# Rework of the tail of the cross-attention kernel: the last two batches and last three token tiles across all five engines, with a reordered DVE turn

A Trainium2 kernel in raw Bass, reviewed for correctness before it was run.

## The reference

~~~python
import numpy as np
import jax
import jax.numpy as jnp
def _softmax(x, axis=-1):
    return jax.nn.softmax(x, axis=axis)
def _gelu(x):
    return jax.nn.gelu(x, approximate=True)
def _silu(x):
    return jax.nn.silu(x)
def _sigmoid(x):
    return jax.nn.sigmoid(x)
def _layernorm(x, axis=-1, eps=1e-05):
    m = jnp.mean(x, axis=axis, keepdims=True)
    v = jnp.var(x, axis=axis, keepdims=True)
    return (x - m) / jnp.sqrt(v + eps)
def _scatter_add(tgt, idx, src, axis=0):
    return tgt.at[idx].add(src)
def _segment_sum(src, seg, n):
    return jax.ops.segment_sum(src, seg, n)
kernel_name = 'mk_xattn_seq_d1_seqx_r2_7e8176'
def setup_inputs(seed: int=0):
    np.random.seed(seed)
    _w = jnp.asarray
    def _rec_inputs():
        import jax
        import jax.numpy as jnp
        _rk = jax.random.key(seed)
        x = -0.000125 + 0.9999 * jax.random.normal(jax.random.fold_in(_rk, 1), (16, 100, 512), jnp.float32)
        _lenS = 100 - jax.random.randint(jax.random.fold_in(_rk, 7), (16,), 0, max(1, 100 // 4) + 1, jnp.int32)
        _lenS2 = 722 - jax.random.randint(jax.random.fold_in(_rk, 8), (16,), 0, max(1, 722 // 4) + 1, jnp.int32)
        _ctx_512P = jax.random.normal(jax.random.fold_in(_rk, 11), (16, 16, 256), jnp.float32)
        _ctx_512c = jax.random.dirichlet(jax.random.fold_in(_rk, 511), 0.3 * jnp.ones((16,), jnp.float32), (16, 722))
        _ctx_512t = jnp.einsum('bsk,bkd->bsd', _ctx_512c, _ctx_512P)
        _ctx_512t = _ctx_512t * jax.lax.rsqrt(jnp.mean(jnp.square(_ctx_512t)) + 1e-12) * 0.953939
        ctx_512 = 0.000227908 + 0.99994 * (_ctx_512t + 0.3 * jax.random.normal(jax.random.fold_in(_rk, 611), (16, 722, 256), jnp.float32))
        return (x, ctx_512)
    x, ctx_512 = _rec_inputs()
    def _L0_xattn_setup():
        import jax, jax.numpy as jnp
        import numpy as np
        B, T, E = (8, 2048, 512)
        M, L = (128, 256)
        EPS = 1e-06
        key = jax.random.key(seed)
        ks = jax.random.split(key, 5)
        return {'emb': jax.random.normal(ks[0], (B, T, E), dtype=jnp.float32), 'latent': jax.random.normal(ks[1], (B, M, L), dtype=jnp.float32), 'Wq': jax.random.normal(ks[2], (E, E), dtype=jnp.float32) * (1.0 / np.sqrt(E)), 'bq': jnp.zeros((E,), dtype=jnp.float32), 'Wk': jax.random.normal(ks[3], (L, E), dtype=jnp.float32) * (1.0 / np.sqrt(L)), 'bk': jnp.zeros((E,), dtype=jnp.float32), 'Wv': jax.random.normal(ks[4], (L, E), dtype=jnp.float32) * (1.0 / np.sqrt(L)), 'bv': jnp.zeros((E,), dtype=jnp.float32), 'gamma': jnp.ones((E,), dtype=jnp.float32), 'beta': jnp.zeros((E,), dtype=jnp.float32)}
    _L0_xattn_all = _L0_xattn_setup()
    _L0_xattn_in = {k: v for k, v in _L0_xattn_all.items() if k in ('Wq', 'bq', 'Wk', 'bk', 'Wv', 'bv', 'gamma', 'beta')}
    del _L0_xattn_all
    return {'x': x, 'ctx_512': ctx_512, 'L0_xattn_Wq': _L0_xattn_in['Wq'], 'L0_xattn_bq': _L0_xattn_in['bq'], 'L0_xattn_Wk': _L0_xattn_in['Wk'], 'L0_xattn_bk': _L0_xattn_in['bk'], 'L0_xattn_Wv': _L0_xattn_in['Wv'], 'L0_xattn_bv': _L0_xattn_in['bv'], 'L0_xattn_gamma': _L0_xattn_in['gamma'], 'L0_xattn_beta': _L0_xattn_in['beta']}
def reference(x, ctx_512, L0_xattn_Wq, L0_xattn_bq, L0_xattn_Wk, L0_xattn_bk, L0_xattn_Wv, L0_xattn_bv, L0_xattn_gamma, L0_xattn_beta):
    import jax
    import jax.numpy as jnp
    def _L0_xattn_ref(emb, latent, Wq, bq, Wk, bk, Wv, bv, gamma, beta):
        import jax, jax.numpy as jnp
        import numpy as np
        B, T, E = (8, 2048, 512)
        M, L = (128, 256)
        EPS = 1e-06
        q = jnp.einsum('bte,ef->btf', emb, Wq) + bq
        k = jnp.einsum('bml,le->bme', latent, Wk) + bk
        v = jnp.einsum('bml,le->bme', latent, Wv) + bv
        scale = 1.0 / jnp.sqrt(jnp.asarray(E, dtype=q.dtype))
        w = jnp.einsum('bte,bme->btm', q, k) * scale
        w = jax.nn.softmax(w, axis=1)
        pred = jnp.einsum('btm,bme->bte', w, v)
        x = pred + emb
        mu = jnp.mean(x, axis=-1, keepdims=True)
        var = jnp.var(x, axis=-1, keepdims=True)
        return (x - mu) * jax.lax.rsqrt(var + EPS) * gamma + beta
    x = _L0_xattn_ref(x, ctx_512, L0_xattn_Wq, L0_xattn_bq, L0_xattn_Wk, L0_xattn_bk, L0_xattn_Wv, L0_xattn_bv, L0_xattn_gamma, L0_xattn_beta)
    return x
_drawn_inputs = setup_inputs
def setup_inputs(seed=0):
    import zlib
    import numpy as np
    out = dict(_drawn_inputs(seed))
    spreads = {'L0_xattn_bq': (0.0, 0.1),
     'L0_xattn_bk': (0.0, 0.1),
     'L0_xattn_bv': (0.0, 0.1),
     'L0_xattn_gamma': (1.0, 0.2),
     'L0_xattn_beta': (0.0, 0.1)}
    factors = {}
    for name, (base, spread) in spreads.items():
        noise = np.random.default_rng([zlib.crc32(name.encode()), seed]).standard_normal(out[name].shape)
        drawn = base * np.exp(spread * noise) if base else spread * noise
        out[name] = jnp.asarray(drawn.astype(out[name].dtype))
    for name, factor in factors.items():
        out[name] = (out[name] * factor).astype(out[name].dtype)
    return out
~~~

## The kernel before

This version passed the check below.

Parts that the change does not touch are left out, as marked.

~~~python
from contextlib import ExitStack
import concourse.bass as bass
from concourse import mybir
ALU = mybir.AluOpType
ACT = mybir.ActivationFunctionType
AX = mybir.AxisListType
F32 = mybir.dt.float32
F32R = mybir.dt.float32r
P = 128
EPS = 1e-6
CTX_ROWS = 722
MC_CHUNKS = 6
def xattn(nc, xT, x, ctxT, ctx, Wqk, Wv, bv, gamma, beta, out):
    B, T, E = x.shape
    L = Wv.shape[0]
    EC, LC = E // P, L // P
    M = CTX_ROWS
    MC = MC_CHUNKS
    MP = -(-M // MC)
    KT = ctxT.shape[2]
    ML = M - (MC - 1) * MP
    HALF = MC // 2
    GB = 4
    NG = B // GB
    GT = GB * T
    NT = -(-B * T // P)
    HEAD = B * T - (NT - 1) * P
    EH = EC // 2
    SCALE = float(E) ** -0.5
    assert HALF * T <= 512 and GT <= 512 and NG % 2 == 0 and B % 2 == 0
    with ExitStack() as stack:
        def sb(name, shape, dt=F32):
            return stack.enter_context(nc.sbuf_tensor(name, shape, dt))
        def ps(name, shape):
            return stack.enter_context(nc.psum_tensor(name, shape, F32))
        def sem(name):
            return stack.enter_context(nc.semaphore(name))
        WARM = 9
# ... lines 39 to 64 left out
        G = sb("G", [P, LC, B * T])
# ... lines 66 to 120 left out
        G_summed = sem("G_summed")
        c_summed = sem("c_summed")
        G_set = sem("G_set")
        c_set = sem("c_set")
        S_done = sem("S_done")
        S_read = sem("S_read")
        negmax_set = sem("negmax_set")
        exp_done = sem("exp_done")
        rall_set = sem("rall_set")
        rinv_set = sem("rinv_set")
        prob_set = sem("prob_set")
        probsum_set = sem("probsum_set")
        U_done = sem("U_done")
        Uhi_set = sem("Uhi_set")
        Ulo_set = sem("Ulo_set")
        last_U_done = sem("last_U_done")
        last_Uhi_set = sem("last_Uhi_set")
        last_Ulo_set = sem("last_Ulo_set")
        last_Y_done = sem("last_Y_done")
        last_y_set = sem("last_y_set")
        last_result_set = sem("last_result_set")
        left_scaled_set = sem("left_scaled_set")
        left_result_set = sem("left_result_set")
        right_result_set = sem("right_result_set")
        wsum_done = sem("wsum_done")
        wsum_set = sem("wsum_set")
        bvw_set = sem("bvw_set")
        resid_set = sem("resid_set")
        Y_done = sem("Y_done")
        y_set = sem("y_set")
        stats_set = sem("stats_set")
        meanvar_set = sem("meanvar_set")
        vareps_set = sem("vareps_set")
        rstd_set = sem("rstd_set")
        centred_set = sem("centred_set")
        scaled_set = sem("scaled_set")
        result_set = sem("result_set")
# ... lines 158 to 172 left out
        def tile_from(j):
            return 0 if j == 0 else HEAD + (j - 1) * P
        def tile_rows(j):
            return HEAD if j == 0 else P
        def tokens(j):
            return slice(tile_from(j), tile_from(j) + tile_rows(j))
        def last_batch(j):
            return (tile_from(j) + tile_rows(j) - 1) // T
        def tile_of(b):
            return next((j for j in range(NT) if last_batch(j) == b), None)
        def batch_tokens(b):
            return slice(b * T, (b + 1) * T)
        LAST = NT - 1
        EHALF = E // 2
        halves = [slice(h * EHALF, (h + 1) * EHALF) for h in range(2)]
        last_Y = [ps_Y[:, LAST % 2, 0:EHALF], ps_S[:, 0, 0:EHALF]]
        def rows(c):
            return ML if c == MC - 1 else MP
        def ps_scores(c):
            return ps_S[:, c // HALF, (c % HALF) * T:(c % HALF + 1) * T]
        def split_chunks(ap):
            return ap.rearrange("p (b c t) -> p b c t", b=2, t=T)
        def first_two(b):
            return b < 2
        def each_turn(turn, first):
            for b in range(first, B):
                turn(b, b % 2)
        def exists(b):
            return 0 <= b < B
        def wait_upper_wk(engine, c):
            if c == 0:
                engine.wait_ge(first_wkhi_set, 1)
            else:
                engine.wait_ge(wkhi_set, c)
        block = stack.enter_context(nc.Block())
        @block.sync
        def _(sp):
            for c in range(EC):
                sp.dma_start(wqk[:, c, :], Wqk[c]).then_inc(w_in[c], 16)
            def load_group(g):
                for h in range(2):
                    sp.dma_start(xT_in[:, g, h * EH:(h + 1) * EH, :],
                                 xT[g, h].rearrange("p (c t) -> p c t", t=GT)).then_inc(xT_loaded[g][h], 16)
            def load_ctxT(b, q):
                sp.dma_start(ctxT_in[:, q, 0:LC * M], ctxT[b, :, 0:LC * M]).then_inc(ctxT_loaded[q], 16)
            def load_ctx(b, q):
                sp.dma_start(ctx_in[:, q, :, :], ctx[b].rearrange("p (c l) -> p c l", l=L)).then_inc(ctx_loaded[q], 16)
            def load_x(j):
                sp.dma_start(x_in[0:tile_rows(j), j % 2, :], x_rows[tokens(j), :]).then_inc(x_loaded[j % 2], 16)
            load_group(0)
            load_group(1)
# ... lines 224 to 227 left out
            for there, array in ((bv_rows, bv), (gamma_rows, gamma), (beta_rows, beta)):
                sp.dma_start(there[:, :], array.partition_broadcast(P)).then_inc(rows_in, 16)
            load_ctx(0, 0)
            sp.dma_start(wv_in[:, :, :], Wv.rearrange("(c p) e -> p c e", p=P)).then_inc(wv_loaded, 16)
            load_x(0)
            load_ctx(1, 1)
            load_x(1)
            def next_ctxT(b, q):
                sp.wait_ge(S_done, b - 1)
                load_ctxT(b, q)
            def next_ctx(b, q):
                sp.wait_ge(U_done, b - 1)
                load_ctx(b, q)
            def next_x(j):
                sp.wait_ge(resid_set, j - 1)
                load_x(j)
            next_ctxT(2, 0)
            next_ctxT(3, 1)
            next_ctxT(4, 0)
            next_ctx(2, 0)
            for b in range(3, B + 1):
                if tile_of(b - 1) is not None:
                    next_x(tile_of(b - 1))
                if b + 2 < B:
                    next_ctxT(b + 2, b % 2)
                if b < B:
                    next_ctx(b, b % 2)
            for j in range(NT - 4, NT - 2):
                sp.wait_ge(result_set, j + 1)
                sp.dma_start(out_rows[tokens(j), :], result[0:tile_rows(j), j % 2, :]).then_inc(out_stored[j % 2], 16)
            sp.wait_ge(left_result_set, 1)
            sp.dma_start(out_rows[tokens(LAST - 1), halves[0]], result[:, 1 - LAST % 2, halves[0]]).then_inc(out_stored[1 - LAST % 2], 16)
            sp.wait_ge(right_result_set, 1)
            sp.dma_start(out_rows[tokens(LAST - 1), halves[1]], scaled[:, 1 - LAST % 2, halves[1]]).then_inc(out_stored[1 - LAST % 2], 16)
            sp.wait_ge(last_result_set, 2)
            sp.dma_start(out_rows[tokens(LAST), halves[1]], scaled[:, LAST % 2, halves[1]]).then_inc(out_stored[LAST % 2], 16)
            sp.wait_ge(out_stored[0], 16 * (NT - NT // 2 + 1))
            sp.wait_ge(out_stored[1], 16 * (NT // 2 + 1))
        @block.tensor
        def _(pe):
            banks = [ps_S[:, 0, :], ps_S[:, 1, :], ps_U[:, 0, :], ps_U[:, 1, :]]
            pe.wait_ge(consts_set, 1)
            for _ in range(WARM):
                nc.tensor.matmul(ps_Y[:, 0, 0:P], ones[:, :], ones[:, :], start=True, stop=True)
            for f in range(EC):
                wait_upper_wk(pe, f)
                pe.wait_ge(wqhi_set, f + 1)
                for e in range(EC):
                    nc.tensor.matmul(banks[e][:, 0:L + 2], wq_hi[:, f, e * P:(e + 1) * P], wk_hi[:, f, :],
# ... lines 277 to 282 left out
                for e in range(EC):
                    last = nc.tensor.matmul(banks[e][:, 0:L + 2], wq_lo[:, f, e * P:(e + 1) * P], wk_hi[:, f, :],
                                            start=False, stop=(f == EC - 1))
                    if f == EC - 1:
                        last.then_inc(W_summed, 1)
            def project(g):
                q = g % 2
# ... lines 290 to 296 left out
                for wpart, xpart in ((W_hi, xT_hi), (W_hi, xT_lo), (W_lo, xT_hi)):
                    if xpart is xT_lo:
                        pe.wait_ge(xTlo_set, 2 * (g + 1))
                    for e in range(EC):
                        if g == 0 and xpart is xT_hi:
                            pe.wait_ge(Whi_set if wpart is W_hi else Wlo_set, e + 1)
                        for c in range(LC):
                            last = nc.tensor.matmul(bank[:, c, 0:GT], wpart[:, e, c * P:(c + 1) * P],
                                                    xpart[:, q, e, :], start=(n == 0), stop=(n == 3 * EC - 1))
                        n += 1
                last.then_inc(G_summed, 1)
            def sum_shift(g):
                pe.wait_ge(xuhi_set, g + 1)
# ... lines 310 to 329 left out
            def weighted_ctx(b, q):
# ... lines 331 to 336 left out
                for l in range(LC):
                    for c in range(MC):
                        last = nc.tensor.matmul(ps_U[:, q, l * T:(l + 1) * T],
                                                ctx_in[0:rows(c), q, c, l * P:(l + 1) * P],
                                                prob[0:rows(c), q, c * T:(c + 1) * T], start=(c == 0), stop=(c == MC - 1))
                last.then_inc(U_done, 1)
            def weight_sum(j):
                pe.wait_ge(probsum_set, last_batch(j) + 1)
                if j > 0:
                    pe.wait_ge(wsum_set, j)
                nc.tensor.matmul(ps_w[0:tile_rows(j), 0:1], probsum[0:MP, tokens(j)], ones[0:MP, 0:1],
                                 start=True, stop=True).then_inc(wsum_done, 1)
            def values(j):
                q = j % 2
                pe.wait_ge(Uhi_set, last_batch(j) + 1)
                pe.wait_ge(Ulo_set, last_batch(j) + 1)
                if j >= 2:
                    pe.wait_ge(y_set, j - 1)
                n = 0
                for upart, vpart in ((U_hi, Wv_hi), (U_hi, Wv_lo), (U_lo, Wv_hi)):
                    for l in range(LC):
                        last = nc.tensor.matmul(ps_Y[0:tile_rows(j), q, :], upart[:, l, tokens(j)], vpart[:, l, :],
                                                start=(n == 0), stop=(n == 3 * LC - 1))
                        n += 1
                last.then_inc(Y_done, 1)
            def turn(b, q):
                if exists(b):
                    scores_of(b, q)
# ... lines 365 to 372 left out
            for c in range(LC):
                last = nc.tensor.matmul(ps_w[:, c:c + 1], wkq[:, (EC - 1) % 2, c * P:(c + 1) * P], ones[:, 0:1],
                                        start=True, stop=True)
            last.then_inc(gbias_summed, 1)
            project(1)
            scores_of(0, 0)
            sum_shift(0)
            project(2)
            scores_of(1, 1)
            sum_shift(1)
            project(3)
            sum_shift(2)
            turn(2, 0)
            sum_shift(3)
            pe.wait_ge(Wvhi_set, 1)
            pe.wait_ge(Wvlo_set, 1)
            each_turn(turn, 3)
            weighted_ctx(B - 2, 0)
            weight_sum(NT - 2)
            values(NT - 3)
            values(NT - 2)
            weight_sum(NT - 1)
            pe.wait_ge(ctx_loaded[1], 8 * (B - 2) + 16)
            pe.wait_ge(prob_set, B)
            for l in range(LC):
                pe.wait_ge(Ulo_set, B - 2 if l == 0 else B - 1)
                for c in range(MC):
                    last = nc.tensor.matmul(ps_U[:, 1 - l, l * T:(l + 1) * T],
                                            ctx_in[0:rows(c), 1, c, l * P:(l + 1) * P],
                                            prob[0:rows(c), 1, c * T:(c + 1) * T], start=(c == 0), stop=(c == MC - 1))
                last.then_inc(last_U_done, 1)
            pe.wait_ge(y_set, NT - 2)
            pe.wait_ge(S_read, B)
            for l in range(LC):
                for upart, vpart in ((U_hi, Wv_hi), (U_hi, Wv_lo), (U_lo, Wv_hi)):
                    if upart is U_lo:
                        pe.wait_ge(last_Ulo_set, l + 1)
                    else:
                        pe.wait_ge(last_Uhi_set, l + 1)
                    for h in range(2):
                        done = nc.tensor.matmul(last_Y[h], upart[:, l, tokens(LAST)], vpart[:, l, halves[h]],
                                                start=(l == 0 and upart is U_hi and vpart is Wv_hi),
                                                stop=(l == LC - 1 and upart is U_lo))
                        if l == LC - 1 and upart is U_lo:
                            done.then_inc(last_Y_done, 1)
        @block.scalar
        def _(act):
            def upper_half(g):
                q = g % 2
                if g >= 2:
                    act.wait_ge(G_summed, g - 1)
                for h in range(2):
                    act.wait_ge(xT_loaded[g][h], 16)
                    nc.scalar.activation(xT_hi[:, q, h * EH:(h + 1) * EH, :], xT_in[:, g, h * EH:(h + 1) * EH, :],
                                         ACT.Copy).then_inc(xThi_set, 1)
            def take_group(g):
                bank = ps_Y if g % 2 == 0 else ps_U
                act.wait_ge(G_summed, g + 1)
                for c in range(LC):
                    last = nc.scalar.activation(G[:, c, g * GT:(g + 1) * GT], bank[:, c, 0:GT], ACT.Identity,
                                                bias=g_bias[:, c:c + 1])
                last.then_inc(G_set, 1)
            def upper_shift(g):
                act.wait_ge(xu_step, EC * (g + 1))
                if g >= 2:
                    act.wait_ge(c_summed, g - 1)
                nc.scalar.activation(xu_hi[:, g % 2, :], xu[:, (EC - 1) % 2, :], ACT.Copy).then_inc(xuhi_set, 1)
            def take_shift(g):
                act.wait_ge(c_summed, g + 1)
                nc.scalar.activation(c_rows[:, g * GT:(g + 1) * GT], ps_c[:, 0:GT], ACT.Copy).then_inc(c_set, 1)
            def exponentials(b, q):
                act.wait_ge(negmax_set, b + 1)
                if not first_two(b):
                    act.wait_ge(prob_set, b - 1)
                for c in range(MC):
                    last = nc.scalar.activation(expo[0:MP, q, c * T:(c + 1) * T], scores[0:MP, q, c * T:(c + 1) * T],
                                                ACT.Exp, bias=negmax[0:MP, q, c:c + 1],
                                                accum_out=expsum[0:MP, q, c:c + 1])
                last.then_inc(exp_done, 1)
            def upper_U(b, q):
                act.wait_ge(U_done, b + 1)
                nc.scalar.activation(U_hi[:, :, batch_tokens(b)],
                                     ps_U[:, q, 0:LC * T].rearrange("p (l t) -> p l t", t=T),
                                     ACT.Copy).then_inc(Uhi_set, 1)
            def value_bias(j):
                q, n = j % 2, tile_rows(j)
                act.wait_ge(wsum_done, j + 1)
                nc.scalar.activation(wsum[0:n, q:q + 1], ps_w[0:n, 0:1], ACT.Copy).then_inc(wsum_set, 1)
                act.wait_ge(wsum_set, j + 1)
                if j >= 2:
                    act.wait_ge(resid_set, j - 1)
                nc.scalar.activation(bvw[0:n, q, :], bv_rows[0:n, :], ACT.Copy, scale=wsum[0:n, q:q + 1]).then_inc(bvw_set, 1)
            def scale_rows(j):
                q, n = j % 2, tile_rows(j)
                act.wait_ge(centred_set, j + 1)
                act.wait_ge(rstd_set, j + 1)
                if j >= 2:
# ... lines 470 to 472 left out
            def store(j):
                act.wait_ge(result_set, j + 1)
                act.dma_start(out_rows[tokens(j), :], result[0:tile_rows(j), j % 2, :]).then_inc(out_stored[j % 2], 16)
            def turn(b, q):
                if exists(b - 3):
                    upper_U(b - 3, 1 - q)
# ... lines 479 to 486 left out
            act.wait_ge(consts_set, 1)
            nc.scalar.activation(ones_r[:, :], ones[:, :], ACT.Copy).then_inc(onesr_set, 1)
            for f in range(EC):
                act.wait_ge(w_in[f], 16)
                if f > 0:
                    nc.scalar.activation(wk_hi[:, f, :], wkT[:, f, :], ACT.Copy).then_inc(wkhi_set, 1)
                nc.scalar.activation(wq_hi[:, f, :], wqT[:, f, :], ACT.Copy).then_inc(wqhi_set, 1)
            upper_half(0)
            for e in range(EC):
                act.wait_ge(W_summed, e + 1)
                nc.scalar.activation(W_hi[:, e, :], banks[e][:, 0:L], ACT.Copy, scale=SCALE).then_inc(Whi_set, 1)
            upper_half(1)
            act.wait_ge(gbias_summed, 1)
            nc.scalar.activation(g_bias[:, :], ps_w[:, 0:LC], ACT.Copy, scale=SCALE).then_inc(gbias_set, 1)
            act.wait_ge(gbias_set, 1)
            take_group(0)
# ... lines 503 to 510 left out
            upper_shift(2)
            act.wait_ge(wv_loaded, 16)
            nc.scalar.activation(Wv_hi[:, :, :], wv_in[:, :, :], ACT.Copy).then_inc(Wvhi_set, 1)
            take_shift(1)
            exponentials(1, 1)
            take_group(3)
            take_shift(2)
            upper_shift(3)
            act.wait_ge(rows_in, 48)
            upper_U(0, 0)
            exponentials(2, 0)
            take_shift(3)
            value_bias(0)
            exponentials(3, 1)
            each_turn(turn, 4)
            upper_U(B - 3, 1)
            value_bias(NT - 3)
            scale_rows(NT - 4)
            upper_U(B - 2, 0)
            value_bias(NT - 2)
            value_bias(NT - 1)
            for l in range(LC):
                act.wait_ge(last_U_done, l + 1)
                nc.scalar.activation(U_hi[:, l, batch_tokens(B - 1)], ps_U[:, 1 - l, l * T:(l + 1) * T],
                                     ACT.Copy).then_inc(last_Uhi_set, 1)
                if l == 0:
                    scale_rows(NT - 3)
            act.wait_ge(centred_set, NT - 1)
            act.wait_ge(rstd_set, NT - 1)
            act.wait_ge(result_set, NT - 3)
            nc.scalar.activation(scaled[:, 1 - LAST % 2, halves[0]], centred[:, 1 - LAST % 2, halves[0]], ACT.Copy,
                                 scale=rstd[:, 1 - LAST % 2:2 - LAST % 2]).then_inc(left_scaled_set, 1)
            act.wait_ge(last_result_set, 1)
            act.dma_start(out_rows[tokens(LAST), halves[0]], scaled[:, LAST % 2, halves[0]]).then_inc(out_stored[LAST % 2], 16)
        @block.vector
        def _(dve):
            nc.vector.memset(ones[:, :], 1.0).then_inc(consts_set, 1)
            nc.vector.memset(neg_half[:, :], -0.5).then_inc(consts_set, 1)
            for c in range(EC):
                dve.wait_ge(w_in[c], 16)
                if c == 0:
                    nc.vector.tensor_copy(wk_hi[:, c, :], wkT[:, c, :]).then_inc(first_wkhi_set, 1)
                wait_upper_wk(dve, c)
                nc.vector.tensor_tensor(wk_lo[:, c, :], wkT[:, c, :], wk_hi[:, c, :].bitcast(F32), ALU.subtract).then_inc(wklo_set, 1)
                dve.wait_ge(wqhi_set, c + 1)
                nc.vector.tensor_tensor(wq_lo[:, c, :], wqT[:, c, :], wq_hi[:, c, :].bitcast(F32), ALU.subtract).then_inc(wqlo_set, 1)
            def weigh_by_bq():
                for c in range(EC):
                    if c == 0:
                        nc.vector.tensor_scalar(wkq[:, 0, :], wkT[:, 0, :], bq_col[:, 0:1], None, ALU.mult).then_inc(wkq_step, 1)
                    else:
                        dve.wait_ge(wkq_step, c)
                        nc.vector.scalar_tensor_tensor(wkq[:, c % 2, :], wkT[:, c, :], bq_col[:, c:c + 1],
                                                       wkq[:, (c - 1) % 2, :], ALU.mult, ALU.add).then_inc(wkq_step, 1)
            banks = [ps_S[:, 0, :], ps_S[:, 1, :], ps_U[:, 0, :], ps_U[:, 1, :]]
            def lower_half(g):
# ... lines 567 to 569 left out
                for h in range(2):
                    dve.wait_ge(xThi_set, 2 * g + h + 1)
                    nc.vector.tensor_tensor(xT_lo[:, q, h * EH:(h + 1) * EH, :], xT_in[:, g, h * EH:(h + 1) * EH, :],
                                            xT_hi[:, q, h * EH:(h + 1) * EH, :].bitcast(F32),
                                            ALU.subtract).then_inc(xTlo_set, 1)
            def weigh_by_u(g):
                q = g % 2
                if g >= 1:
                    dve.wait_ge(xulo_set, g)
                nc.vector.tensor_scalar(xu[:, 0, :], xT_in[:, g, 0, :], u_col[:, 0:1], bb_col[:, 0:1],
                                        ALU.mult, ALU.add).then_inc(xu_step, 1)
                for e in range(1, EC):
                    dve.wait_ge(xu_step, EC * g + e)
                    nc.vector.scalar_tensor_tensor(xu[:, e % 2, :], xT_in[:, g, e, :], u_col[:, e:e + 1],
                                                   xu[:, (e - 1) % 2, :], ALU.mult, ALU.add).then_inc(xu_step, 1)
            def lower_shift(g):
                dve.wait_ge(xuhi_set, g + 1)
# ... lines 587 to 590 left out
            def maxima(b, q):
# ... lines 592 to 596 left out
                nc.vector.tensor_tensor(split_chunks(scores[0:MP, q, :]),
                                        ps_S[0:MP, :, 0:HALF * T].rearrange("p b (c t) -> p b c t", t=T),
                                        shift, ALU.add).then_inc(S_read, 1)
                dve.wait_ge(S_read, b + 1)
                nc.vector.tensor_reduce(negmax[0:MP, q, :], scores[0:MP, q, :].rearrange("p (c t) -> p c t", t=T),
                                        AX.X, ALU.max, negate=True).then_inc(negmax_set, 1)
            def normaliser(b, q):
                dve.wait_ge(exp_done, b + 1)
                nc.vector.reciprocal(rall[0:MP, q, :], expsum[0:MP, q, :]).then_inc(rall_set, 1)
                dve.wait_ge(rall_set, b + 1)
                nc.vector.tensor_tensor(rinv[0:MP, q, :], rall[0:MP, q, :], mask[0:MP, :], ALU.mult).then_inc(rinv_set, 1)
            def chunk_sum(b, q):
                dve.wait_ge(prob_set, b + 1)
                nc.vector.tensor_reduce(probsum[0:MP, batch_tokens(b)], prob[0:MP, q, :].rearrange("p (c t) -> p t c", t=T),
                                        AX.X, ALU.add).then_inc(probsum_set, 1)
            def lower_U(b, q):
                dve.wait_ge(Uhi_set, b + 1)
                nc.vector.tensor_tensor(U_lo[:, :, batch_tokens(b)],
                                        ps_U[:, q, 0:LC * T].rearrange("p (l t) -> p l t", t=T),
                                        U_hi[:, :, batch_tokens(b)].bitcast(F32), ALU.subtract).then_inc(Ulo_set, 1)
            def add_residual(j):
                q, n = j % 2, tile_rows(j)
                dve.wait_ge(Y_done, j + 1)
                dve.wait_ge(resid_set, j + 1)
                nc.vector.tensor_tensor(y[0:n, q, :], ps_Y[0:n, q, :], resid[0:n, q, :], ALU.add).then_inc(y_set, 1)
            def row_stats(j):
                q, n = j % 2, tile_rows(j)
                dve.wait_ge(y_set, j + 1)
                nc.vector.bn_stats(stats[0:n, q, :], y[0:n, q, :]).then_inc(stats_set, 1)
                dve.wait_ge(stats_set, j + 1)
            def aggregate(j):
                q, n = j % 2, tile_rows(j)
                nc.vector.bn_aggr(meanvar[0:n, q, :], stats[0:n, q, :]).then_inc(meanvar_set, 1)
                dve.wait_ge(meanvar_set, j + 1)
                if j >= 2:
                    dve.wait_ge(scaled_set, j - 1)
                nc.vector.tensor_scalar(vareps[0:n, q:q + 1], meanvar[0:n, q, 1:2], EPS, None, ALU.add).then_inc(vareps_set, 1)
            def centred_rows(j):
                q, n = j % 2, tile_rows(j)
                nc.vector.scalar_tensor_tensor(centred[0:n, q, :], y[0:n, q, :], meanvar[0:n, q, 0:1], gamma_rows[0:n, :],
                                               ALU.subtract, ALU.mult).then_inc(centred_set, 1)
            def centre(j):
                aggregate(j)
                centred_rows(j)
            def turn(b, q):
                j = tile_of(b - 3)
                normaliser(b - 1, 1 - q)
                if exists(b - 3):
                    lower_U(b - 3, 1 - q)
                maxima(b, q)
                if j is not None:
                    add_residual(j)
                    row_stats(j)
                chunk_sum(b - 1, 1 - q)
                if j is not None:
                    centre(j)
            lower_half(0)
            for e in range(EC):
                dve.wait_ge(Whi_set, e + 1)
                nc.vector.scalar_tensor_tensor(W_lo[:, e, :], banks[e][:, 0:L], SCALE, W_hi[:, e, :].bitcast(F32),
                                               ALU.mult, ALU.subtract).then_inc(Wlo_set, 1)
            for e in range(EC):
                nc.vector.tensor_scalar(u_col[:, e:e + 1], banks[e][:, L:L + 1], SCALE, None, ALU.mult).then_inc(u_set, 1)
            weigh_by_bq()
            lower_half(1)
            dve.wait_ge(wkq_step, EC)
            nc.vector.tensor_scalar(bb_col[:, :], wkq[:, (EC - 1) % 2, L:L + 1], SCALE, None, ALU.mult).then_inc(bb_set, 1)
            dve.wait_ge(bb_set, 1)
            dve.wait_ge(u_set, EC)
            nc.vector.memset(ps_scores(MC - 1), 0.0).then_inc(scores_zeroed, 1)
            weigh_by_u(0)
            lower_shift(0)
# ... lines 669 to 678 left out
            chunk_sum(0, 0)
            lower_shift(2)
            weigh_by_u(3)
            dve.wait_ge(rows_in, 48)
            lower_shift(3)
            normaliser(1, 1)
            maxima(2, 0)
            lower_U(0, 0)
            chunk_sum(1, 1)
            normaliser(2, 0)
            maxima(3, 1)
            add_residual(0)
            row_stats(0)
            chunk_sum(2, 0)
            centre(0)
            each_turn(turn, 4)
            normaliser(B - 1, 1)
            lower_U(B - 3, 1)
            lower_U(B - 2, 0)
            chunk_sum(B - 1, 1)
            add_residual(NT - 3)
            row_stats(NT - 3)
            centre(NT - 3)
            add_residual(NT - 2)
            for l in range(LC):
                dve.wait_ge(last_Uhi_set, l + 1)
                nc.vector.tensor_tensor(U_lo[:, l, batch_tokens(B - 1)], ps_U[:, 1 - l, l * T:(l + 1) * T],
                                        U_hi[:, l, batch_tokens(B - 1)].bitcast(F32),
                                        ALU.subtract).then_inc(last_Ulo_set, 1)
                if l == 0:
                    row_stats(NT - 2)
                    aggregate(NT - 2)
            centred_rows(NT - 2)
            dve.wait_ge(resid_set, NT)
            for h in range(2):
                dve.wait_ge(last_Y_done, h + 1)
                nc.vector.tensor_tensor(y[:, LAST % 2, halves[h]], last_Y[h], resid[:, LAST % 2, halves[h]],
                                        ALU.add).then_inc(last_y_set, 1)
            dve.wait_ge(last_y_set, 2)
            nc.vector.bn_stats(stats[:, LAST % 2, :], y[:, LAST % 2, :]).then_inc(stats_set, 1)
            dve.wait_ge(stats_set, NT)
            nc.vector.bn_aggr(meanvar[:, LAST % 2, :], stats[:, LAST % 2, :]).then_inc(meanvar_set, 1)
            dve.wait_ge(meanvar_set, NT)
            dve.wait_ge(scaled_set, NT - 2)
            nc.vector.tensor_scalar(vareps[:, LAST % 2:LAST % 2 + 1], meanvar[:, LAST % 2, 1:2], EPS, None,
                                    ALU.add).then_inc(vareps_set, 1)
            centred_rows(NT - 1)
            def scale_and_shift(j, part, done):
                q, n = j % 2, tile_rows(j)
                nc.vector.scalar_tensor_tensor(scaled[0:n, q, part], centred[0:n, q, part], rstd[0:n, q:q + 1],
                                               beta_rows[0:n, part], ALU.mult, ALU.add).then_inc(done, 1)
            dve.wait_ge(rstd_set, NT - 1)
            dve.wait_ge(centred_set, NT)
            dve.wait_ge(result_set, NT - 2)
            scale_and_shift(NT - 2, halves[1], right_result_set)
            dve.wait_ge(rstd_set, NT)
            for h in range(2):
                scale_and_shift(LAST, halves[h], last_result_set)
        @block.gpsimd
        def _(pool):
            nc.gpsimd.memset(mask[:, :], 1.0).then_inc(mask_set, 1)
            pool.wait_ge(mask_set, 1)
            nc.gpsimd.affine_select(out=mask[:, MC - 1:MC], in_=mask[:, MC - 1:MC], compare_op=ALU.is_ge, fill=0.0,
                                    base=ML - 1, pattern=[[0, 1]], channel_multiplier=-1).then_inc(mask_set, 1)
            def probabilities(b, q):
                pool.wait_ge(rinv_set, b + 1)
                if not first_two(b):
                    pool.wait_ge(U_done, b - 1)
                    pool.wait_ge(probsum_set, b - 1)
                nc.gpsimd.tensor_tensor(prob[0:MP, q, :].rearrange("p (c t) -> p c t", t=T),
                                        expo[0:MP, q, :].rearrange("p (c t) -> p c t", t=T),
                                        rinv[0:MP, q, :].unsqueeze(2).to_broadcast([MP, MC, T]),
                                        ALU.mult).then_inc(prob_set, 1)
            def residual(j):
                q, n = j % 2, tile_rows(j)
                pool.wait_ge(x_loaded[q], 16 * (j // 2) + 16)
                pool.wait_ge(bvw_set, j + 1)
                if j >= 2:
                    pool.wait_ge(y_set, j - 1)
                nc.gpsimd.tensor_tensor(resid[0:n, q, :], x_in[0:n, q, :], bvw[0:n, q, :], ALU.add).then_inc(resid_set, 1)
            def inverse_deviation(j):
                q, n = j % 2, tile_rows(j)
                pool.wait_ge(vareps_set, j + 1)
                nc.gpsimd.tensor_tensor(rstd[0:n, q:q + 1], vareps[0:n, q:q + 1], neg_half[0:n, :], ALU.pow).then_inc(rstd_set, 1)
            def finish(j):
                q, n = j % 2, tile_rows(j)
                pool.wait_ge(scaled_set, j + 1)
                if j >= 2:
                    pool.wait_ge(out_stored[q], 16 * (j // 2))
                nc.gpsimd.tensor_tensor(result[0:n, q, :], scaled[0:n, q, :], beta_rows[0:n, :], ALU.add).then_inc(result_set, 1)
            def turn(b, q):
                if tile_of(b - 4) is not None:
                    inverse_deviation(tile_of(b - 4))
                if tile_of(b - 3) is not None:
                    residual(tile_of(b - 3))
                if tile_of(b - 4) is not None:
                    finish(tile_of(b - 4))
                if exists(b - 1):
                    probabilities(b - 1, 1 - q)
            pool.wait_ge(mask_set, 2)
            pool.wait_ge(consts_set, 2)
            turn(1, 1)
            pool.wait_ge(Wvhi_set, 1)
            nc.gpsimd.tensor_tensor(Wv_lo[:, :, :], wv_in[:, :, :], Wv_hi[:, :, :].bitcast(F32),
                                    ALU.subtract).then_inc(Wvlo_set, 1)
            pool.wait_ge(rows_in, 48)
            each_turn(turn, 2)
            inverse_deviation(NT - 4)
            residual(NT - 3)
            probabilities(B - 1, 1)
            residual(NT - 2)
            finish(NT - 4)
            inverse_deviation(NT - 3)
            residual(NT - 1)
            inverse_deviation(NT - 2)
            finish(NT - 3)
            q = (NT - 2) % 2
            pool.wait_ge(left_scaled_set, 1)
            pool.wait_ge(out_stored[q], 16 * ((NT - 2) // 2))
            nc.gpsimd.tensor_tensor(result[:, q, halves[0]], scaled[:, q, halves[0]], beta_rows[:, halves[0]],
                                    ALU.add).then_inc(left_result_set, 1)
            inverse_deviation(NT - 1)
def kernel(x, ctx_512, L0_xattn_Wq, L0_xattn_bq, L0_xattn_Wk, L0_xattn_bk, L0_xattn_Wv, L0_xattn_bv,
           L0_xattn_gamma, L0_xattn_beta):
    import numpy as np
# ... lines 804 to 807 left out
    B, T, E = x.shape
    _, M, L = ctx.shape
    assert M == CTX_ROWS
    groups, EC = 4, E // P
    MP = -(-M // MC_CHUNKS)
    GT = B // groups * T
# ... lines 814 to 839 left out
    args = [nc.dram_tensor(n, a.shape, F32, kind="ExternalInput").ap() for n, a in arrays.items()]
    out = nc.dram_tensor("out", x.shape, F32, kind="ExternalOutput").ap()
# ... lines 842 to 844 left out
~~~

## The change

The change shortens the drain of the pipeline after the last scores. The context products of the last two batches are split into four parts that alternate between the two banks of `ps_U`, each with its own high/low split, so that PE, ACT and DVE overlap at a finer grain. The last tile's residual sum stays in PSUM. The last-but-one tile is centred, scaled and stored by halves, with the half that DVE finishes sent first. DVE also takes the lower half of U ahead of the normaliser in each turn.

~~~diff
--- before.py
+++ after.py
@@ -132,14 +132,15 @@
         probsum_set = sem("probsum_set")
         U_done = sem("U_done")
         Uhi_set = sem("Uhi_set")
         Ulo_set = sem("Ulo_set")
-        last_U_done = sem("last_U_done")
-        last_Uhi_set = sem("last_Uhi_set")
-        last_Ulo_set = sem("last_Ulo_set")
+        late_U_done = sem("late_U_done")
+        late_Uhi_set = sem("late_Uhi_set")
+        late_Ulo_set = sem("late_Ulo_set")
         last_Y_done = sem("last_Y_done")
         last_y_set = sem("last_y_set")
         last_result_set = sem("last_result_set")
+        left_centred_set = sem("left_centred_set")
         left_scaled_set = sem("left_scaled_set")
         left_result_set = sem("left_result_set")
         right_result_set = sem("right_result_set")
         wsum_done = sem("wsum_done")
@@ -185,18 +186,20 @@
         LAST = NT - 1
         EHALF = E // 2
         halves = [slice(h * EHALF, (h + 1) * EHALF) for h in range(2)]
         last_Y = [ps_Y[:, LAST % 2, 0:EHALF], ps_S[:, 0, 0:EHALF]]
+        last_y = [ps_Y[:, LAST % 2, halves[h]] for h in range(2)]
+        late_parts = [(b, l) for b in (B - 2, B - 1) for l in range(LC)]
         def rows(c):
             return ML if c == MC - 1 else MP
         def ps_scores(c):
             return ps_S[:, c // HALF, (c % HALF) * T:(c % HALF + 1) * T]
         def split_chunks(ap):
             return ap.rearrange("p (b c t) -> p b c t", b=2, t=T)
         def first_two(b):
             return b < 2
-        def each_turn(turn, first):
-            for b in range(first, B):
+        def each_turn(turn, first, last=B):
+            for b in range(first, last):
                 turn(b, b % 2)
         def exists(b):
             return 0 <= b < B
         def wait_upper_wk(engine, c):
@@ -254,12 +257,12 @@
                     next_ctx(b, b % 2)
             for j in range(NT - 4, NT - 2):
                 sp.wait_ge(result_set, j + 1)
                 sp.dma_start(out_rows[tokens(j), :], result[0:tile_rows(j), j % 2, :]).then_inc(out_stored[j % 2], 16)
+            sp.wait_ge(right_result_set, 1)
+            sp.dma_start(out_rows[tokens(LAST - 1), halves[1]], scaled[:, 1 - LAST % 2, halves[1]]).then_inc(out_stored[1 - LAST % 2], 16)
             sp.wait_ge(left_result_set, 1)
             sp.dma_start(out_rows[tokens(LAST - 1), halves[0]], result[:, 1 - LAST % 2, halves[0]]).then_inc(out_stored[1 - LAST % 2], 16)
-            sp.wait_ge(right_result_set, 1)
-            sp.dma_start(out_rows[tokens(LAST - 1), halves[1]], scaled[:, 1 - LAST % 2, halves[1]]).then_inc(out_stored[1 - LAST % 2], 16)
             sp.wait_ge(last_result_set, 2)
             sp.dma_start(out_rows[tokens(LAST), halves[1]], scaled[:, LAST % 2, halves[1]]).then_inc(out_stored[LAST % 2], 16)
             sp.wait_ge(out_stored[0], 16 * (NT - NT // 2 + 1))
             sp.wait_ge(out_stored[1], 16 * (NT // 2 + 1))
@@ -386,36 +389,55 @@
             sum_shift(3)
             pe.wait_ge(Wvhi_set, 1)
             pe.wait_ge(Wvlo_set, 1)
             each_turn(turn, 3)
-            weighted_ctx(B - 2, 0)
+            def late_U(n):
+                b, l = late_parts[n]
+                pe.wait_ge(ctx_loaded[b % 2], 8 * (b - b % 2) + 16)
+                pe.wait_ge(prob_set, b + 1)
+                if n < 2:
+                    pe.wait_ge(Ulo_set, B - 3 + l)
+                else:
+                    pe.wait_ge(late_Ulo_set, n - 1)
+                for c in range(MC):
+                    last = nc.tensor.matmul(ps_U[:, l, l * T:(l + 1) * T],
+                                            ctx_in[0:rows(c), b % 2, c, l * P:(l + 1) * P],
+                                            prob[0:rows(c), b % 2, c * T:(c + 1) * T], start=(c == 0), stop=(c == MC - 1))
+                last.then_inc(late_U_done, 1)
+            late_U(0)
             weight_sum(NT - 2)
             values(NT - 3)
-            values(NT - 2)
+            late_U(1)
             weight_sum(NT - 1)
-            pe.wait_ge(ctx_loaded[1], 8 * (B - 2) + 16)
-            pe.wait_ge(prob_set, B)
-            for l in range(LC):
-                pe.wait_ge(Ulo_set, B - 2 if l == 0 else B - 1)
-                for c in range(MC):
-                    last = nc.tensor.matmul(ps_U[:, 1 - l, l * T:(l + 1) * T],
-                                            ctx_in[0:rows(c), 1, c, l * P:(l + 1) * P],
-                                            prob[0:rows(c), 1, c * T:(c + 1) * T], start=(c == 0), stop=(c == MC - 1))
-                last.then_inc(last_U_done, 1)
-            pe.wait_ge(y_set, NT - 2)
-            pe.wait_ge(S_read, B)
+            pe.wait_ge(y_set, NT - 3)
             for l in range(LC):
                 for upart, vpart in ((U_hi, Wv_hi), (U_hi, Wv_lo), (U_lo, Wv_hi)):
                     if upart is U_lo:
-                        pe.wait_ge(last_Ulo_set, l + 1)
+                        pe.wait_ge(late_Ulo_set, l + 1)
                     else:
-                        pe.wait_ge(last_Uhi_set, l + 1)
-                    for h in range(2):
-                        done = nc.tensor.matmul(last_Y[h], upart[:, l, tokens(LAST)], vpart[:, l, halves[h]],
-                                                start=(l == 0 and upart is U_hi and vpart is Wv_hi),
-                                                stop=(l == LC - 1 and upart is U_lo))
-                        if l == LC - 1 and upart is U_lo:
-                            done.then_inc(last_Y_done, 1)
+                        pe.wait_ge(late_Uhi_set, l + 1)
+                    last = nc.tensor.matmul(ps_Y[:, 1 - LAST % 2, :], upart[:, l, tokens(LAST - 1)], vpart[:, l, :],
+                                            start=(l == 0 and upart is U_hi and vpart is Wv_hi),
+                                            stop=(l == LC - 1 and upart is U_lo))
+            last.then_inc(Y_done, 1)
+            late_U(2)
+            late_U(3)
+            pe.wait_ge(y_set, NT - 2)
+            pe.wait_ge(S_read, B)
+            def last_values(l, h):
+                for upart, vpart in ((U_hi, Wv_hi), (U_hi, Wv_lo), (U_lo, Wv_hi)):
+                    if upart is U_lo:
+                        pe.wait_ge(late_Ulo_set, l + 3)
+                    else:
+                        pe.wait_ge(late_Uhi_set, l + 3)
+                    done = nc.tensor.matmul(last_Y[h], upart[:, l, tokens(LAST)], vpart[:, l, halves[h]],
+                                            start=(l == 0 and upart is U_hi and vpart is Wv_hi),
+                                            stop=(l == LC - 1 and upart is U_lo))
+                return done
+            last_values(0, 0)
+            last_values(0, 1)
+            last_values(1, 0).then_inc(last_Y_done, 1)
+            last_values(1, 1).then_inc(last_Y_done, 1)
         @block.scalar
         def _(act):
             def upper_half(g):
                 q = g % 2
@@ -522,21 +544,23 @@
             take_shift(3)
             value_bias(0)
             exponentials(3, 1)
             each_turn(turn, 4)
+            def late_upper(n):
+                b, l = late_parts[n]
+                act.wait_ge(late_U_done, n + 1)
+                nc.scalar.activation(U_hi[:, l, batch_tokens(b)], ps_U[:, l, l * T:(l + 1) * T], ACT.Copy).then_inc(late_Uhi_set, 1)
             upper_U(B - 3, 1)
             value_bias(NT - 3)
+            late_upper(0)
+            value_bias(NT - 2)
             scale_rows(NT - 4)
-            upper_U(B - 2, 0)
-            value_bias(NT - 2)
+            late_upper(1)
             value_bias(NT - 1)
-            for l in range(LC):
-                act.wait_ge(last_U_done, l + 1)
-                nc.scalar.activation(U_hi[:, l, batch_tokens(B - 1)], ps_U[:, 1 - l, l * T:(l + 1) * T],
-                                     ACT.Copy).then_inc(last_Uhi_set, 1)
-                if l == 0:
-                    scale_rows(NT - 3)
-            act.wait_ge(centred_set, NT - 1)
+            late_upper(2)
+            scale_rows(NT - 3)
+            late_upper(3)
+            act.wait_ge(left_centred_set, 1)
             act.wait_ge(rstd_set, NT - 1)
             act.wait_ge(result_set, NT - 3)
             nc.scalar.activation(scaled[:, 1 - LAST % 2, halves[0]], centred[:, 1 - LAST % 2, halves[0]], ACT.Copy,
                                  scale=rstd[:, 1 - LAST % 2:2 - LAST % 2]).then_inc(left_scaled_set, 1)
@@ -639,11 +663,11 @@
                 aggregate(j)
                 centred_rows(j)
             def turn(b, q):
                 j = tile_of(b - 3)
-                normaliser(b - 1, 1 - q)
                 if exists(b - 3):
                     lower_U(b - 3, 1 - q)
+                normaliser(b - 1, 1 - q)
                 maxima(b, q)
                 if j is not None:
                     add_residual(j)
                     row_stats(j)
@@ -690,51 +714,69 @@
             add_residual(0)
             row_stats(0)
             chunk_sum(2, 0)
             centre(0)
-            each_turn(turn, 4)
+            each_turn(turn, 4, B - 1)
+            lower_U(B - 4, 0)
+            normaliser(B - 2, 0)
+            maxima(B - 1, 1)
+            add_residual(NT - 4)
+            row_stats(NT - 4)
+            chunk_sum(B - 2, 0)
+            aggregate(NT - 4)
+            lower_U(B - 3, 1)
             normaliser(B - 1, 1)
-            lower_U(B - 3, 1)
-            lower_U(B - 2, 0)
+            centred_rows(NT - 4)
+            def late_lower(n):
+                b, l = late_parts[n]
+                dve.wait_ge(late_Uhi_set, n + 1)
+                nc.vector.tensor_tensor(U_lo[:, l, batch_tokens(b)], ps_U[:, l, l * T:(l + 1) * T],
+                                        U_hi[:, l, batch_tokens(b)].bitcast(F32), ALU.subtract).then_inc(late_Ulo_set, 1)
+            def centred_half(j, h, done):
+                q = j % 2
+                nc.vector.scalar_tensor_tensor(centred[:, q, halves[h]], y[:, q, halves[h]], meanvar[:, q, 0:1],
+                                               gamma_rows[:, halves[h]], ALU.subtract, ALU.mult).then_inc(done, 1)
+            def scale_and_shift(j, h, done):
+                q = j % 2
+                nc.vector.scalar_tensor_tensor(scaled[:, q, halves[h]], centred[:, q, halves[h]], rstd[:, q:q + 1],
+                                               beta_rows[:, halves[h]], ALU.mult, ALU.add).then_inc(done, 1)
+            late_lower(0)
             chunk_sum(B - 1, 1)
             add_residual(NT - 3)
+            late_lower(1)
             row_stats(NT - 3)
-            centre(NT - 3)
+            aggregate(NT - 3)
             add_residual(NT - 2)
-            for l in range(LC):
-                dve.wait_ge(last_Uhi_set, l + 1)
-                nc.vector.tensor_tensor(U_lo[:, l, batch_tokens(B - 1)], ps_U[:, 1 - l, l * T:(l + 1) * T],
-                                        U_hi[:, l, batch_tokens(B - 1)].bitcast(F32),
-                                        ALU.subtract).then_inc(last_Ulo_set, 1)
-                if l == 0:
-                    row_stats(NT - 2)
-                    aggregate(NT - 2)
-            centred_rows(NT - 2)
+            centred_rows(NT - 3)
+            row_stats(NT - 2)
+            late_lower(2)
+            aggregate(NT - 2)
+            centred_half(NT - 2, 0, left_centred_set)
+            late_lower(3)
+            centred_half(NT - 2, 1, centred_set)
+            dve.wait_ge(centred_set, NT - 1)
+            dve.wait_ge(rstd_set, NT - 1)
+            dve.wait_ge(result_set, NT - 3)
+            scale_and_shift(NT - 2, 1, right_result_set)
+            q = LAST % 2
             dve.wait_ge(resid_set, NT)
             for h in range(2):
                 dve.wait_ge(last_Y_done, h + 1)
-                nc.vector.tensor_tensor(y[:, LAST % 2, halves[h]], last_Y[h], resid[:, LAST % 2, halves[h]],
-                                        ALU.add).then_inc(last_y_set, 1)
+                nc.vector.tensor_tensor(last_y[h], last_Y[h], resid[:, q, halves[h]], ALU.add).then_inc(last_y_set, 1)
             dve.wait_ge(last_y_set, 2)
-            nc.vector.bn_stats(stats[:, LAST % 2, :], y[:, LAST % 2, :]).then_inc(stats_set, 1)
+            nc.vector.bn_stats(stats[:, q, :], ps_Y[:, q, :]).then_inc(stats_set, 1)
             dve.wait_ge(stats_set, NT)
-            nc.vector.bn_aggr(meanvar[:, LAST % 2, :], stats[:, LAST % 2, :]).then_inc(meanvar_set, 1)
+            nc.vector.bn_aggr(meanvar[:, q, :], stats[:, q, :]).then_inc(meanvar_set, 1)
             dve.wait_ge(meanvar_set, NT)
             dve.wait_ge(scaled_set, NT - 2)
-            nc.vector.tensor_scalar(vareps[:, LAST % 2:LAST % 2 + 1], meanvar[:, LAST % 2, 1:2], EPS, None,
-                                    ALU.add).then_inc(vareps_set, 1)
-            centred_rows(NT - 1)
-            def scale_and_shift(j, part, done):
-                q, n = j % 2, tile_rows(j)
-                nc.vector.scalar_tensor_tensor(scaled[0:n, q, part], centred[0:n, q, part], rstd[0:n, q:q + 1],
-                                               beta_rows[0:n, part], ALU.mult, ALU.add).then_inc(done, 1)
-            dve.wait_ge(rstd_set, NT - 1)
+            nc.vector.tensor_scalar(vareps[:, q:q + 1], meanvar[:, q, 1:2], EPS, None, ALU.add).then_inc(vareps_set, 1)
+            nc.vector.scalar_tensor_tensor(centred[:, q, :], ps_Y[:, q, :], meanvar[:, q, 0:1], gamma_rows[:, :],
+                                           ALU.subtract, ALU.mult).then_inc(centred_set, 1)
             dve.wait_ge(centred_set, NT)
+            dve.wait_ge(rstd_set, NT)
             dve.wait_ge(result_set, NT - 2)
-            scale_and_shift(NT - 2, halves[1], right_result_set)
-            dve.wait_ge(rstd_set, NT)
             for h in range(2):
-                scale_and_shift(LAST, halves[h], last_result_set)
+                scale_and_shift(LAST, h, last_result_set)
         @block.gpsimd
         def _(pool):
             nc.gpsimd.memset(mask[:, :], 1.0).then_inc(mask_set, 1)
             pool.wait_ge(mask_set, 1)
@@ -783,10 +825,10 @@
                                     ALU.subtract).then_inc(Wvlo_set, 1)
             pool.wait_ge(rows_in, 48)
             each_turn(turn, 2)
             inverse_deviation(NT - 4)
+            probabilities(B - 1, 1)
             residual(NT - 3)
-            probabilities(B - 1, 1)
             residual(NT - 2)
             finish(NT - 4)
             inverse_deviation(NT - 3)
             residual(NT - 1)
~~~

## The check

The check is the build for the chip, then a run in the instruction-level simulator with its race detector on. The run must end, and the outputs must be finite and agree with the reference within bounds. The ways it can end:

A. it passes
B. a data race: two accesses to the same memory (SBUF, PSUM or DRAM) that nothing orders, a PSUM bank conflict among them
C. a semaphore race: a wait that different increments can meet, or an increment or clear that is not ordered with a wait and can change what the wait sees
D. deadlock or hang: instructions wait on each other for ever, whether the build finds the cycle, the simulator stops, or the run times out
E. NaN or inf turns up in an output or on the way
F. wrong values: finite, but they differ from the reference by more than the check allows
G. a read of memory that was never written or still holds another tile's data, or an access out of bounds
H. the build refuses the kernel: no space, an operand or instruction that the hardware rules do not allow, or a check of the builder such as low-precision accumulation
I. the chip stops the program with an error

## The review, before the run

Constants: B=16, T=100, NT=13, HEAD=64, LAST=12. Tiles 9, 10, 11 and 12 end in batches 12, 13, 14 and 15.

**ps_U.** `late_U` uses bank `l`.
- Parts 0 and 1 wait `Ulo_set` 13 and 14, so the readers of batch 12 (bank 0) and batch 13 (bank 1) are finished.
- Parts 2 and 3 wait `late_Ulo_set` 1 and 2. `late_lower` itself waits for `late_upper`, so both readers of each bank are covered.
- `ctx_loaded` must reach 8·14+16 = 128, which is eight loads per parity.

**Counts after the split.** `U_done`, `Uhi_set` and `Ulo_set` now stop at 14.
- - Their largest waits are 14: `next_ctx(15)`, `probabilities(15)`, `upper_U(13)`, `lower_U(13)`, `values(10)` and `late_U(1)`.
- `Y_done` reaches 12, `centred_set` 13, `scaled_set` 11 and `result_set` 11. All match their waits.

**values for tile 11.** Its batch 13 columns are covered by the waits in `values(10)`, and its batch 14 columns by `late_Uhi_set`/`late_Ulo_set` 1 and 2. `y_set` ≥ 10 frees `ps_Y` bank 1.

**Last tile.**
- `y_set` ≥ 11 and `S_read` ≥ 16 free both destinations.
- When DVE takes half 0 in `ps_Y` bank 0, PE is writing only `ps_S` bank 0, so no bank is shared.
- Half 1 is written to columns 256:512 of `ps_Y` bank 0 after PE has finished with that bank.
- The instructions have one PSUM tensor input each and are fp32. `last_y_set` ≥ 2 orders `bn_stats`.

**Deadlock.** The tail was walked in order.
- - `lower_U(b-3)` ahead of `normaliser(b-1)` needs only `upper_U(b-3)`, the first step of ACT's turn, and work from earlier turns.
- `late_lower(1)` needs `scale_rows(9)`, which needs `centred_rows(9)` and `inverse_deviation(9)`; both come earlier.
- `add_residual(11)` needs late parts 0 and 1 only.
- `late_lower(3)` needs `scale_rows(10)`, and `centred_rows(10)` precedes it.
- No cycle was found.

**Small buffers.** `centred`, `vareps`, `rstd`, `resid`, `bvw` and `expo` keep their guards through `scaled_set`, `y_set`, `resid_set` and `prob_set`, and `prob` through `U_done` and `probsum_set`.

**out_stored[1]: the least trusted place.** Pool reuses `result[:, 1, halves[0]]` for tile 11 behind `pool.wait_ge(out_stored[q], 16 * ((NT - 2) // 2))`, that is 80. This is meant to say that the stores of tiles 1, 3, 5, 7 and 9 have ended.

In the earlier version, SP issued the left store of tile 11 first. That store waits for `left_result_set`, which comes after Pool's wait. No further increment of `out_stored[1]` could therefore be in flight at the wait.

Now SP does `sp.wait_ge(right_result_set, 1)` and issues the right store first, incrementing the same semaphore. `right_result_set` needs `centred_set` 12, `rstd_set` 12 and `result_set` 10.
- `rstd_set` 12 comes from `inverse_deviation(11)`, which Pool issues before `finish(10)` and before the wait for 80.
- SP's own wait for `result_set` 11 goes through `out_stored[0]`, not `out_stored[1]`.
- Nothing on this path waits for the store of tile 9 to complete.

From 64, the value 80 can thus be reached by tile 9's 16, by the right half's 16, or by a mixture. Being on the same SP queue does not help. The Trainium skill's page "DMA: Bandwidth & Descriptors" says that completion is not FIFO per issuing engine, and that two DMAs in flight on one semaphore can satisfy an intermediate wait early.

The consequence would be Pool overwriting `result` while tile 9 is still being read. In time the store of tile 9 probably finishes well before, so the values would likely be right. A detector working on order would still object to the wait itself.

The rest of the kernel avoids this pattern: `w_in[c]` and `xT_loaded[g][h]` are separate per load, and `rows_in` is waited only at its total. The final totals, 128 and 112, are unambiguous.

**Numerics.** The same terms are summed in fp32, with the last `y` held in PSUM. No uninitialised read was found.

Chances: A 0.16, B 0.09, C 0.68, D 0.02, E 0.005, F 0.015, G 0.01, H 0.015, I 0.005.

Forecast: C

## The result

The version failed with a semaphore race.

~~~text
SemaphoreRace: SP (I-157) increments semaphore 121:out_stored1 from 80 to 96 and is not ordered after Pool (I-2075)'s wait for it >= 80, which can be met by SP (I-153) (incremented it to 80) and also by this update: on hardware the wait may pass after either.
~~~

## The repair

A later version passed the same check. Against the failing version:

~~~diff
--- before.py
+++ after.py
@@ -137,18 +137,19 @@
         late_Uhi_set = sem("late_Uhi_set")
         late_Ulo_set = sem("late_Ulo_set")
         last_Y_done = sem("last_Y_done")
         last_y_set = sem("last_y_set")
         last_result_set = sem("last_result_set")
         left_centred_set = sem("left_centred_set")
         left_scaled_set = sem("left_scaled_set")
         left_result_set = sem("left_result_set")
         right_result_set = sem("right_result_set")
+        right_stored = sem("right_stored")
         wsum_done = sem("wsum_done")
         wsum_set = sem("wsum_set")
         bvw_set = sem("bvw_set")
         resid_set = sem("resid_set")
         Y_done = sem("Y_done")
         y_set = sem("y_set")
         stats_set = sem("stats_set")
         meanvar_set = sem("meanvar_set")
         vareps_set = sem("vareps_set")
@@ -253,25 +254,26 @@
                     next_x(tile_of(b - 1))
                 if b + 2 < B:
                     next_ctxT(b + 2, b % 2)
                 if b < B:
                     next_ctx(b, b % 2)
             for j in range(NT - 4, NT - 2):
                 sp.wait_ge(result_set, j + 1)
                 sp.dma_start(out_rows[tokens(j), :], result[0:tile_rows(j), j % 2, :]).then_inc(out_stored[j % 2], 16)
             sp.wait_ge(right_result_set, 1)
-            sp.dma_start(out_rows[tokens(LAST - 1), halves[1]], scaled[:, 1 - LAST % 2, halves[1]]).then_inc(out_stored[1 - LAST % 2], 16)
+            sp.dma_start(out_rows[tokens(LAST - 1), halves[1]], scaled[:, 1 - LAST % 2, halves[1]]).then_inc(right_stored, 16)
             sp.wait_ge(left_result_set, 1)
             sp.dma_start(out_rows[tokens(LAST - 1), halves[0]], result[:, 1 - LAST % 2, halves[0]]).then_inc(out_stored[1 - LAST % 2], 16)
             sp.wait_ge(last_result_set, 2)
             sp.dma_start(out_rows[tokens(LAST), halves[1]], scaled[:, LAST % 2, halves[1]]).then_inc(out_stored[LAST % 2], 16)
             sp.wait_ge(out_stored[0], 16 * (NT - NT // 2 + 1))
-            sp.wait_ge(out_stored[1], 16 * (NT // 2 + 1))
+            sp.wait_ge(out_stored[1], 16 * (NT // 2))
+            sp.wait_ge(right_stored, 16)
         @block.tensor
         def _(pe):
             banks = [ps_S[:, 0, :], ps_S[:, 1, :], ps_U[:, 0, :], ps_U[:, 1, :]]
             pe.wait_ge(consts_set, 1)
             for _ in range(WARM):
                 nc.tensor.matmul(ps_Y[:, 0, 0:P], ones[:, :], ones[:, :], start=True, stop=True)
             for f in range(EC):
                 wait_upper_wk(pe, f)
                 pe.wait_ge(wqhi_set, f + 1)
~~~

## Which parts matter

Each of these was run through the same check:

- only the part of the repair at lines 146 to 146 (from `wsum_done = sem("wsum_done")`) of the failing version: failed with a semaphore race, as before
- the repair without its part at lines 262 to 262 (from `sp.dma_start(out_rows[tokens(LAST - 1), halves[1]], scaled[:, 1 - LAST`) of the failing version: failed with a semaphore race, as before
- the repair without its part at lines 268 to 268 (from `sp.wait_ge(out_stored[1], 16 * (NT // 2 + 1))`) of the failing version: deadlocked ("DeadlockException: Deadlock detected! / simulate(): machine quiescent with 5 timeline(s) still parked — deadlock: /   core 0 I-2078: parked on SemWait { wait: SyncWait { sync_type: semaphore, id: 121, ant_name: Some("out_stored1"), wait_mode: sem_ge_imm, wait_value: Some(112), wait_reg: None }, receive_overhead_ns: 0 }")

## Why

The fault lies in the semaphore `out_stored[1]`, which counts finished stores of odd-numbered tiles. NT is 13, so LAST is 12. Tiles 1, 3, 5, 7 and 9 bring it to 5·16 = 80, and the two half stores of tile 11 add 32.

Before Pool writes tile 11's left half into `result[:, 1, halves[0]]`, it runs `pool.wait_ge(out_stored[q], 16 * ((NT - 2) // 2))`. Here q is 1 and the value is 80. The wait is meant to say that tile 9's store has finished reading that slot.

In the version that passed, SP first ran `sp.wait_ge(left_result_set, 1)` and issued the left store. Pool raises `left_result_set` only after its wait for 80. SP reached the right store still later, so no increment past 80 could come before Pool had passed.

The change swapped the two stores. SP now runs `sp.wait_ge(right_result_set, 1)` and issues the right store first, still on `out_stored[1 - LAST % 2]`. DVE raises `right_result_set` after `centred_set` 12, `rstd_set` 12 and `result_set` 10.

On Pool, `inverse_deviation(NT - 2)` gives `rstd_set` 12 and stands before `finish(NT - 3)` and the wait for 80. SP's preceding wait, `result_set` ≥ 11, is met by that `finish(NT - 3)`, which also stands before it. Nothing makes the right store follow Pool's wait.

Counting along SP's instructions from tile 9's store gives: that store, a wait, tile 10's store, a wait, the right half. This fits I-153 and I-157 in the message. I-153 takes the semaphore to 80 and I-157 takes it from 80 to 96. The tool says that Pool's I-2075 can be met by either.

The repair gives the right half its own semaphore: `.then_inc(right_stored, 16)`. From 64, only tile 9's store can then bring `out_stored[1]` to 80 while Pool waits. The one remaining increment, the left store, again follows `left_result_set`. The wait once more means what it was written to mean, so this cures the fault and does not merely silence the check.

The runs of parts agree:
- The declaration of `right_stored` alone fails as before.
- The repair without the changed store also fails as before, so the redirected increment is the active line.
- The repair without its part at SP's closing waits deadlocks. SP's last wait on `out_stored[1]` asks for 16·7 = 112. All six stores that still increment it stand before that wait and supply only 96, and nothing after it adds more. The message shows a wait for 112 on `out_stored1`.

The corrected total is therefore bookkeeping that the redirection needs. The added `sp.wait_ge(right_stored, 16)` keeps SP waiting for the right half.

The repair leaves alone the rest of the change: `late_U`, `late_upper`, `late_lower`, the reordered DVE turn and the last `y` in PSUM. The repaired version passes with all of them, so none of them is enough to cause this failure. Restoring the left-first order of the two stores should also remove the race, at the cost of delaying the right half (not run).

The evidence does not settle whether the failing version's outputs were right, since the check stopped at the race.

## On a chip

It could do harm: Pool might overwrite the left half of `result` slot 1 while some DMA engines have yet to read tile 9 from it, so wrong rows could be stored. This rests on the Trainium skill's page "DMA: Bandwidth & Descriptors", which says each engine adds its own +1 and that two DMAs in flight on one semaphore can fill a count early. No chip run is shown, and tile 10's store and other work stand between the two stores, so how often it would strike is not known.

## The review in hindsight

The review forecast the right letter and named the lines. The deciding step was to ask what else may raise `out_stored[1]` while Pool waits for 80, and then to compare the two store orders: "No further increment of `out_stored[1]` could therefore be in flight at the wait", against "Now SP does `sp.wait_ge(right_result_set, 1)` and issues the right store first". It then traced `right_result_set` back through `rstd_set` 12 and found its source ahead of the wait in Pool's order.

One statement is looser than its source. It says that 80 can be reached "by the right half's 16" alone. Both stores have 128 partitions and go out from SP, so by the DMA page they use the same 16 engines, and each engine's +1 lands after that engine's earlier writes, tile 9's +1 among them. On a chip the supported danger is the mixture, some engines two ahead and others still on tile 9. The checker's message, which names whole updates, gives the same verdict, so the forecast did not depend on it.

## What to carry to other kernels

When stores or loads that share a counting semaphore are reordered, go back to every wait for an intermediate value of that semaphore and list the increments that can arrive before it passes. Each DMA increment that the wait is not meant to count must be kept from being in flight together with those that it counts, for instance by ordering it after the wait with a signal that the waiting engine raises later. If one cannot be, give that DMA its own semaphore, wait on that semaphore wherever the old total stood for that DMA, and correct every total that counted it, or the closing wait will deadlock.
